# A change to a kernel

A Trainium2 kernel in Tile. Each change is traced through the code before it is run; then its result is given, and at the end why.

## The inputs

From the reference program:

~~~python
kernel_name = 'mk_adj_resnorm_d2_adj_512_1a5dda'
def setup_inputs(seed: int = 0):
    np.random.seed(seed)
    _w = jnp.asarray
    def _rec_inputs():
        import jax
        import jax.numpy as jnp
        _gk = jax.random.key(seed)
        x = 7.22e-05 + 1 * jax.random.normal(jax.random.fold_in(_gk, 1), (128, 128, 512), jnp.float32)
        _w = (1.0 + jnp.arange(128, dtype=jnp.float32)) ** -0.5
        _w = _w / _w.mean()
        _pij = jnp.clip(0.03125 * _w[:, None] * _w[None, :], 0.0, 1.0)
        _a = jax.random.uniform(jax.random.fold_in(_gk, 2), (128, 128, 128)) < _pij
        adj = _a.astype(jnp.int32)
        return x, adj
    x, adj = _rec_inputs()
    def _L0_gnn_setup():
        import jax, jax.numpy as jnp
        import numpy as np
        EMBED_DIM = 512
        N_HEADS = 8
        HEAD_DIM = EMBED_DIM // N_HEADS
        NEG_INF = -1000000000.0
        key = jax.random.key(seed)
        ks = jax.random.split(key, 10)
        bs, n_agents = (64, 256)
        inputs = jax.random.normal(ks[0], (bs, n_agents, EMBED_DIM), dtype=jnp.float32)
        adj = jax.random.randint(ks[1], (bs, n_agents, n_agents), 0, 2, dtype=jnp.int32)
        s = 1.0 / np.sqrt(EMBED_DIM)
        Wq = jax.random.normal(ks[2], (EMBED_DIM, EMBED_DIM), dtype=jnp.float32) * s
        Wk = jax.random.normal(ks[3], (EMBED_DIM, EMBED_DIM), dtype=jnp.float32) * s
        Wv = jax.random.normal(ks[4], (EMBED_DIM, EMBED_DIM), dtype=jnp.float32) * s
        Wo = jax.random.normal(ks[5], (EMBED_DIM, EMBED_DIM), dtype=jnp.float32) * s
        bq = jnp.zeros((EMBED_DIM,), jnp.float32)
        bk = jnp.zeros((EMBED_DIM,), jnp.float32)
        bv = jnp.zeros((EMBED_DIM,), jnp.float32)
        bo = jnp.zeros((EMBED_DIM,), jnp.float32)
        return {'inputs': inputs, 'adj': adj, 'Wq': Wq, 'bq': bq, 'Wk': Wk, 'bk': bk, 'Wv': Wv, 'bv': bv, 'Wo': Wo, 'bo': bo}
    _L0_gnn_all = _L0_gnn_setup()
    _L0_gnn_in = {k: v for k, v in _L0_gnn_all.items() if k in ('Wq', 'bq', 'Wk', 'bk', 'Wv', 'bv', 'Wo', 'bo', )}
    del _L0_gnn_all
    def _L1_gnn_setup():
        import jax, jax.numpy as jnp
        import numpy as np
        ALPHA = 0.2
        MASK_VAL = -1000000000.0
        key = jax.random.key(seed)
        k1, k2, k3, k4 = jax.random.split(key, 4)
        B, N, F_in, F_out = (8, 2048, 512, 512)
        h = jax.random.normal(k1, (B, N, F_in), dtype=jnp.float32)
        adj = jax.random.randint(k2, (B, N, N), 0, 2, dtype=jnp.int32)
        def xavier(k, shape, gain=1.414):
            fan_in, fan_out = (shape[0], shape[1])
            bound = gain * np.sqrt(6.0 / (fan_in + fan_out))
            return jax.random.uniform(k, shape, jnp.float32, -bound, bound)
        W = xavier(k3, (F_in, F_out))
        a = xavier(k4, (2 * F_out, 1))
        return {'h': h, 'adj': adj, 'W': W, 'a': a}
    _L1_gnn_all = _L1_gnn_setup()
    _L1_gnn_in = {k: v for k, v in _L1_gnn_all.items() if k in ('W', 'a', )}
    del _L1_gnn_all
    return {
        "x": x,
        "adj": adj,
        "L0_gnn_Wq": _L0_gnn_in["Wq"],
        "L0_gnn_bq": _L0_gnn_in["bq"],
        "L0_gnn_Wk": _L0_gnn_in["Wk"],
        "L0_gnn_bk": _L0_gnn_in["bk"],
        "L0_gnn_Wv": _L0_gnn_in["Wv"],
        "L0_gnn_bv": _L0_gnn_in["bv"],
        "L0_gnn_Wo": _L0_gnn_in["Wo"],
        "L0_gnn_bo": _L0_gnn_in["bo"],
        "L1_gnn_W": _L1_gnn_in["W"],
        "L1_gnn_a": _L1_gnn_in["a"],
    }
~~~

## The kernel

This version passes the check below.

~~~python
from contextlib import ExitStack
import concourse.bass as bass
import concourse.tile as tile
from concourse import mybir
from concourse.masks import make_identity
from concourse._compat import with_exitstack
F32 = mybir.dt.float32
I32 = mybir.dt.int32
AF = mybir.ActivationFunctionType
ALU = mybir.AluOpType
AX = mybir.AxisListType
N_BATCH = 128
@with_exitstack
def tile_two_graph_layers(ctx: ExitStack, tc: tile.TileContext, x, adj, wq, bq, wk, bk, wv, bv, wo, bo, w, a, out,
                          n_batch=N_BATCH):
    nc = tc.nc
    P = 128
    D = x.shape[2]
    NC = D // P
    H = 8
    DH = D // H
    G = 4
    NG = n_batch // G
    NEG = -1.0e9
    EPS = 1e-5
    ALPHA = 0.2
    const = ctx.enter_context(tc.tile_pool(name="const", bufs=1))
    two = ctx.enter_context(tc.tile_pool(name="two", bufs=2))
    small = ctx.enter_context(tc.tile_pool(name="small", bufs=4))
    ps_big = ctx.enter_context(tc.tile_pool(name="ps_big", bufs=2, space=bass.MemoryType.PSUM))
    ps = ctx.enter_context(tc.tile_pool(name="ps", bufs=4, space=bass.MemoryType.PSUM))
    X, ADJ, MASK, XT, QT, KT, V, PR, PRT, OT, X1, EI, EJ, AT, RI, ATT, ZT = ({} for _ in range(17))
    def load(g):
        X[g] = two.tile([P, G, D], F32, tag="x", name=f"x_{g}", bufs=4)
        ADJ[g] = two.tile([P, G, P], I32, tag="adj", name=f"adj_{g}", bufs=4)
        b0 = g * G
        if g == 0:
            for i in range(G):
                nc.sync.dma_start(X[g][:, i, :], x[i])
        else:
            nc.sync.dma_start(X[g], x[b0:b0 + G].rearrange("b n d -> n b d"))
        nc.sync.dma_start(ADJ[g], adj[b0:b0 + G].rearrange("b n m -> n b m"))
    load(0)
    ident = const.tile([P, P], F32, tag="ident", name="ident")
    make_identity(nc, ident)
    half = const.tile([P, 1], F32, tag="half", name="half")
    nc.gpsimd.memset(half, -0.5)
    def load_weight(src, name, queue):
        t = const.tile([P, NC, D], F32, tag=name, name=name)
        for c in range(NC):
            queue.dma_start(t[:, c, :], src[c * P:(c + 1) * P, :])
        return t
    def per_partition(src, name):
        t = const.tile([P, NC], F32, tag=name, name=name)
        nc.gpsimd.dma_start(t, src.rearrange("(c p) -> p c", p=P))
        return t
    def on_all_partitions(src, offset, name):
        t = const.tile([P, D], F32, tag=name, name=name)
        nc.gpsimd.dma_start(t, bass.AP(tensor=src.tensor, offset=src.offset + offset, ap=[[0, P], [1, D]]))
        return t
    wq_sb = load_weight(wq, "wq", nc.scalar)
    wk_sb = load_weight(wk, "wk", nc.sync)
    wv_sb = load_weight(wv, "wv", nc.scalar)
    wo_sb = load_weight(wo, "wo", nc.sync)
    w_sb = load_weight(w, "w", nc.sync)
    bq_sb = per_partition(bq, "bq")
    bk_sb = per_partition(bk, "bk")
    bv_bc = on_all_partitions(bv, 0, "bv")
    bo_bc = on_all_partitions(bo, 0, "bo")
    qscale = 1.0 / DH ** 0.5
    bqs = const.tile([P, NC], F32, tag="bqs", name="bqs")
    nc.vector.tensor_scalar_mul(bqs, bq_sb, qscale)
    def layer_norm(dst, src, name):
        st = small.tile([P, nc.vector.BN_STATS_DIM], F32, tag="st", name=f"st_{name}")
        mv = small.tile([P, nc.vector.BN_AGGR_DIM], F32, tag="mv", name=f"mv_{name}")
        rstd = small.tile([P, 1], F32, tag="rstd", name=f"rstd_{name}")
        nc.vector.bn_stats(st, src)
        nc.vector.bn_aggr(mv, st)
        nc.gpsimd.tensor_scalar(rstd, mv[:, 1:2], EPS, None, op0=ALU.add)
        nc.gpsimd.tensor_tensor(rstd, rstd, half, op=ALU.pow)
        nc.vector.tensor_scalar(dst, src, mv[:, 0:1], rstd, op0=ALU.subtract, op1=ALU.mult)
    wa_bc = []
    def fold_a_into_w():
        for s in range(2):
            a_bc = two.tile([P, D], F32, tag="o", name=f"a_bc{s}")
            nc.gpsimd.dma_start(a_bc, bass.AP(tensor=a.tensor, offset=a.offset + s * D, ap=[[0, P], [1, D]]))
            wa = const.tile([P, NC], F32, tag=f"wa{s}", name=f"wa{s}")
            for c in range(NC):
                scr = two.tile([P, D], F32, tag="y", name=f"wa_scr{s}_{c}")
                nc.vector.scalar_tensor_tensor(scr, w_sb[:, c, :], 1.0, a_bc, op0=ALU.mult, op1=ALU.mult,
                                               accum_out=wa[:, c:c + 1])
            rep = two.tile([P, NC, P], F32, tag="scr", name=f"wa_rep{s}")
            nc.vector.tensor_copy(rep, wa.unsqueeze(2).to_broadcast([P, NC, P]))
            p = ps.tile([P, NC, P], F32, tag="ps", name=f"pwa{s}")
            for c in range(NC):
                nc.tensor.transpose(p[:, c, :], rep[:, c, :], ident)
            t = const.tile([P, D], F32, tag=f"wa_bc{s}", name=f"wa_bc{s}")
            nc.vector.tensor_copy(t, p.rearrange("p c k -> p (c k)"))
            wa_bc.append(t)
    def x_transpose(b):
        g, i = divmod(b, G)
        if i == 0:
            MASK[g] = two.tile([P, G, P], I32, tag="mask", name=f"mask_{g}", bufs=3)
            nc.vector.tensor_scalar(MASK[g], ADJ[g], 0.0, None, op0=ALU.is_gt)
            XT[g] = two.tile([P, NC, G, P], F32, tag="xT", name=f"xT_{g}")
        p = ps.tile([P, NC, P], F32, tag="ps", name=f"pxT_{b}")
        for c in range(NC):
            nc.tensor.transpose(p[:, c, :], X[g][:, i, c * P:(c + 1) * P], ident)
        nc.vector.tensor_copy(XT[g][:, :, i, :], p)
    def heads_on_partitions(g, f, store, w_t, bias, scale, name):
        if f == 0:
            store[g] = two.tile([P, NC, G, P], F32, tag=name, name=f"{name}_{g}")
        p = ps.tile([P, G, P], F32, tag="ps", name=f"p{name}_{g}_{f}")
        for c in range(NC):
            nc.tensor.matmul(p, w_t[:, c, f * P:(f + 1) * P], XT[g][:, c, :, :],
                             start=(c == 0), stop=(c == NC - 1))
        nc.scalar.activation(store[g][:, f, :, :], p, AF.Identity, bias=bias[:, f:f + 1], scale=scale)
    def values(b):
        g, i = divmod(b, G)
        p = ps.tile([P, D], F32, tag="ps", name=f"pv_{b}")
        for c in range(NC):
            nc.tensor.matmul(p, XT[g][:, c, i, :], wv_sb[:, c, :], start=(c == 0), stop=(c == NC - 1))
        V[b] = two.tile([P, D], F32, tag="v", name=f"v_{b}", bufs=6)
        nc.vector.tensor_add(V[b], p, bv_bc)
    def attention_weights(b):
        g, i = divmod(b, G)
        s = ps_big.tile([P, 2, H // 2, P], F32, tag="big", name=f"s_{b}")
        for hp in range(H // 2):
            for j in range(2):
                r = slice(j * DH, (j + 1) * DH)
                nc.tensor.matmul(s[:, j, hp, :], QT[g][r, hp, i, :], KT[g][r, hp, i, :], start=True, stop=True)
        pr = two.tile([P, H, P], F32, tag="pr", name=f"pr_{b}")
        nc.gpsimd.memset(pr, NEG)
        nc.vector.copy_predicated(pr, MASK[g][:, i, :].unsqueeze(1).to_broadcast([P, H, P]),
                                  s.rearrange("p j h k -> p (j h) k"))
        nmax = small.tile([P, H], F32, tag="nmax", name=f"nmax_{b}")
        nc.vector.tensor_reduce(nmax, pr, AX.X, ALU.max, negate=True)
        tot = small.tile([P, H], F32, tag="tot", name=f"tot_{b}")
        for h in range(H):
            nc.scalar.activation(pr[:, h, :], pr[:, h, :], AF.Exp, bias=nmax[:, h:h + 1], scale=1.0,
                                 accum_out=tot[:, h:h + 1])
        nc.vector.reciprocal(tot, tot)
        nc.gpsimd.tensor_tensor(pr, pr, tot.unsqueeze(2).to_broadcast([P, H, P]), op=ALU.mult)
        PR[b] = pr
    def attention_weights_t(b):
        pr = PR.pop(b)
        pT = ps_big.tile([P, 2, H // 2, P], F32, tag="big", name=f"ppT_{b}")
        for j in range(2):
            for hp in range(H // 2):
                nc.tensor.transpose(pT[:, j, hp, :], pr[:, j * (H // 2) + hp, :], ident)
        PRT[b] = two.tile([P, 2, H // 2, P], F32, tag="prT", name=f"prT_{b}")
        nc.scalar.copy(PRT[b], pT)
    def attention_values(b):
        prT, v = PRT.pop(b), V.pop(b)
        po = ps.tile([P, H // 2, P], F32, tag="ps", name=f"po_{b}")
        for hp in range(H // 2):
            for j in range(2):
                h = 2 * hp + j
                nc.tensor.matmul(po[j * DH:(j + 1) * DH, hp, :], v[:, h * DH:(h + 1) * DH], prT[:, j, hp, :],
                                 start=True, stop=True)
        OT[b] = two.tile([P, H // 2, P], F32, tag="oT", name=f"oT_{b}")
        nc.scalar.copy(OT[b], po)
    def attention_output(b):
        g, i = divmod(b, G)
        oT = OT.pop(b)
        py = ps.tile([P, D], F32, tag="ps", name=f"py_{b}")
        for c in range(NC):
            nc.tensor.matmul(py, oT[:, c, :], wo_sb[:, c, :], start=(c == 0), stop=(c == NC - 1))
        o = two.tile([P, D], F32, tag="o", name=f"o_{b}")
        nc.vector.tensor_add(o, py, bo_bc)
        nc.vector.scalar_tensor_tensor(o, o, 0.0, X[g][:, i, :], op0=ALU.max, op1=ALU.add)
        X1[b] = two.tile([P, D], F32, tag="x1", name=f"x1_{b}", bufs=4)
        layer_norm(X1[b], o, f"0_{b}")
        for s, store in ((1, EJ), (0, EI)):
            store[b] = small.tile([P, 1], F32, tag=f"e{s}", name=f"e{s}_{b}")
            scr = two.tile([P, D], F32, tag="scr", name=f"scr{s}_{b}")
            nc.vector.scalar_tensor_tensor(scr, X1[b], 1.0, wa_bc[s], op0=ALU.mult, op1=ALU.mult,
                                           accum_out=store[b])
    def graph_weights(b):
        g, i = divmod(b, G)
        pj = ps.tile([P, P], F32, tag="ps", name=f"pj_{b}")
        nc.tensor.transpose(pj, EJ.pop(b).to_broadcast([P, P]), ident)
        e = two.tile([P, P], F32, tag="e", name=f"e_{b}")
        nc.vector.tensor_scalar(e, pj, EI.pop(b), None, op0=ALU.add)
        nc.vector.scalar_tensor_tensor(e, e, ALPHA, e, op0=ALU.mult, op1=ALU.max)
        at = two.tile([P, P], F32, tag="at", name=f"at_{b}")
        nc.gpsimd.memset(at, NEG)
        nc.vector.copy_predicated(at, ADJ[g][:, i, :], e)
        nmax = small.tile([P, 1], F32, tag="nmax1", name=f"nmax1_{b}")
        nc.vector.tensor_reduce(nmax, at, AX.X, ALU.max, negate=True)
        tot = small.tile([P, 1], F32, tag="tot1", name=f"tot1_{b}")
        nc.scalar.activation(at, at, AF.Exp, bias=nmax, scale=1.0, accum_out=tot)
        RI[b] = small.tile([P, 1], F32, tag="ri", name=f"ri_{b}")
        nc.vector.reciprocal(RI[b], tot)
        AT[b] = at
    def graph_weights_t(b):
        p = ps.tile([P, P], F32, tag="ps", name=f"pat_{b}")
        nc.tensor.transpose(p, AT.pop(b), ident)
        ATT[b] = two.tile([P, P], F32, tag="attT", name=f"attT_{b}")
        nc.vector.tensor_copy(ATT[b], p)
    def graph_mix(b):
        attT = ATT.pop(b)
        p = ps.tile([P, NC, P], F32, tag="ps", name=f"pz_{b}")
        for c in range(NC):
            nc.tensor.matmul(p[:, c, :], X1[b][:, c * P:(c + 1) * P], attT, start=True, stop=True)
        ZT[b] = two.tile([P, NC, P], F32, tag="zT", name=f"zT_{b}")
        nc.scalar.copy(ZT[b], p)
    def graph_output(b):
        zT = ZT.pop(b)
        p = ps.tile([P, D], F32, tag="ps", name=f"ph_{b}")
        for c in range(NC):
            nc.tensor.matmul(p, zT[:, c, :], w_sb[:, c, :], start=(c == 0), stop=(c == NC - 1))
        r = RI.pop(b)
        t = two.tile([P, D], F32, tag="t", name=f"t_{b}")
        nc.scalar.activation(t, p, AF.Exp, scale=r)
        nc.gpsimd.tensor_scalar(t, t, 1.0, -1.0, op0=ALU.min, op1=ALU.add)
        y = two.tile([P, D], F32, tag="y", name=f"y_{b}")
        nc.vector.scalar_tensor_tensor(y, p, r, t, op0=ALU.mult, op1=ALU.max)
        nc.gpsimd.tensor_tensor(y, y, X1.pop(b), op=ALU.add)
        layer_norm(y, y, f"1_{b}")
        nc.sync.dma_start(out[b], y)
    def slot(t):
        def at(stage, b):
            if 0 <= b < n_batch:
                stage(b)
        i = t % G
        g = t // G + 1
        projecting = 0 <= g < NG
        if i == 0 and 0 < g + 2 < NG:
            load(g + 2)
        at(graph_output, t - 3)
        at(attention_weights, t)
        at(attention_weights_t, t - 1)
        at(x_transpose, t + 2 * G)
        at(graph_weights, t - 2)
        if projecting:
            heads_on_partitions(g, i, QT, wq_sb, bqs, qscale, "qT")
        at(attention_values, t - 1)
        if projecting:
            heads_on_partitions(g, i, KT, wk_sb, bk_sb, 1.0, "kT")
        at(graph_weights_t, t - 2)
        at(attention_output, t - 1)
        at(graph_mix, t - 2)
        if projecting:
            values(t + G)
    with tc.manual_schedule(engines={mybir.EngineType.PE}):
        for t in range(-2 * G, n_batch + 3):
            if t == -1:
                fold_a_into_w()
            slot(t)
_INS = ["x", "adj", "L0_gnn_Wq", "L0_gnn_bq", "L0_gnn_Wk", "L0_gnn_bk", "L0_gnn_Wv", "L0_gnn_bv", "L0_gnn_Wo",
        "L0_gnn_bo", "L1_gnn_W", "L1_gnn_a"]
def kernel(**inputs):
    import numpy as _np
    import concourse.bacc as _bacc
    from concourse.bass_utils import run_bass_kernel_spmd as _run
    nc = _bacc.Bacc("TRN2", target_bir_lowering=False, num_devices=1)
    arrays, args = {}, []
    for name in _INS:
        v = _np.ascontiguousarray(inputs[name])
        arrays[f"in_{name}_dram"] = v
        args.append(nc.dram_tensor(f"in_{name}_dram", v.shape, mybir.dt.from_np(v.dtype), kind="ExternalInput").ap())
    shape = arrays["in_x_dram"].shape
    args.append(nc.dram_tensor("out_0_dram", shape, F32, kind="ExternalOutput").ap())
    with tile.TileContext(nc) as tc:
        tile_two_graph_layers(tc, *args)
    r = _run(nc, [arrays], core_ids=[0])
    return r.results[0]["out_0_dram"]
~~~

## The check

Each version is built for the chip and then run in the instruction-level simulator with its race detector on. The run must end, and the outputs must be finite and agree with the reference within bounds. A version can fail by a data race, a semaphore race, a deadlock, NaN or inf, wrong values, a read of memory that it has not written, or a refusal by the build. The simulator fills memory that was never written with NaN and refuses most reads of bytes that still belong to an earlier tile. Tile gives a tile its slot at its first write; tiles of one tag take their slots in the order in which the code first writes them, while other ready work may be reordered; a deadlock over slots is found when the kernel is built.

## Change 1, to the kernel above

~~~diff
--- before.py
+++ after.py
@@ -19,235 +19,411 @@
     NC = D // P
     H = 8
     DH = D // H
-    G = 4
-    NG = n_batch // G
+    HALF = D // 2
+    n_pair = n_batch // 2
     NEG = -1.0e9
     EPS = 1e-5
     ALPHA = 0.2
     const = ctx.enter_context(tc.tile_pool(name="const", bufs=1))
-    two = ctx.enter_context(tc.tile_pool(name="two", bufs=2))
+    work = ctx.enter_context(tc.tile_pool(name="work", bufs=2))
     small = ctx.enter_context(tc.tile_pool(name="small", bufs=4))
-    ps_big = ctx.enter_context(tc.tile_pool(name="ps_big", bufs=2, space=bass.MemoryType.PSUM))
-    ps = ctx.enter_context(tc.tile_pool(name="ps", bufs=4, space=bass.MemoryType.PSUM))
-    X, ADJ, MASK, XT, QT, KT, V, PR, PRT, OT, X1, EI, EJ, AT, RI, ATT, ZT = ({} for _ in range(17))
-    def load(g):
-        X[g] = two.tile([P, G, D], F32, tag="x", name=f"x_{g}", bufs=4)
-        ADJ[g] = two.tile([P, G, P], I32, tag="adj", name=f"adj_{g}", bufs=4)
-        b0 = g * G
-        if g == 0:
-            for i in range(G):
-                nc.sync.dma_start(X[g][:, i, :], x[i])
-        else:
-            nc.sync.dma_start(X[g], x[b0:b0 + G].rearrange("b n d -> n b d"))
-        nc.sync.dma_start(ADJ[g], adj[b0:b0 + G].rearrange("b n m -> n b m"))
+    ps_att = ctx.enter_context(tc.tile_pool(name="ps_att", bufs=1, space=bass.MemoryType.PSUM))
+    ps_acc = ctx.enter_context(tc.tile_pool(name="ps_acc", bufs=1, space=bass.MemoryType.PSUM))
+    ps = ctx.enter_context(tc.tile_pool(name="ps", bufs=3, space=bass.MemoryType.PSUM))
+    order = [("s", 0, .9), ("qk", 0, 1.75), ("qk", 1, 1.75), ("s", 1, .9), ("qk", 2, 1.75), ("qk", 3, 1.75),
+             ("pj", 0, .11), ("pj", 1, .11), ("qk", 4, 1.75), ("ppT", 0, .9), ("qk", 5, 1.75), ("pat", 0, .11),
+             ("pat", 1, .11), ("po", 0, 1.2), ("qk", 6, 1.75), ("zT", 0, .88), ("zT", 1, .88), ("ppT", 1, .9),
+             ("v", 0, .86), ("v", 1, .86), ("v", 2, .86), ("po", 1, 1.2), ("v", 3, .86), ("v", 4, .86),
+             ("v", 5, .86), ("v", 6, .86)] + [("w", j, .86) for j in range(7)] + [("xT", 0, .45), ("xT", 1, .45)] + \
+            [("o", j, .86) for j in range(7)]
+    lag = dict(xT=-2, qk=-1, v=-1, s=0, ppT=0, po=0, o=0, pj=1, pat=1, zT=1, w=1)
+    ends, clock = {}, 0.0
+    for name, j, took in order:
+        clock += took
+        ends[name, j] = clock
+    period = clock + 1.0
+    events = []
+    def at(name, j, p, delay, fn, *args):
+        events.append(((p + lag[name]) * period + ends[name, j] + delay, len(events), fn, args))
+    X, ADJ, MASK, XT, QK, V, PR, PRT, OT, X1, EI, EJ, AT, RI, ATT, ZT, Y = ({} for _ in range(17))
+    MV, RSTD, NMAX, TOT, BL, LX, LO, LZ, ST = ({} for _ in range(9))
+    def load(p):
+        X[p] = work.tile([P, 2, D], F32, tag="x", name=f"x_{p}", bufs=4)
+        ADJ[p] = work.tile([P, 2, P], I32, tag="adj", name=f"adj_{p}", bufs=5)
+        for i in range(2):
+            nc.sync.dma_start(X[p][:, i, :], x[2 * p + i])
+        nc.sync.dma_start(ADJ[p], adj[2 * p:2 * p + 2].rearrange("b n m -> n b m"))
     load(0)
     ident = const.tile([P, P], F32, tag="ident", name="ident")
     make_identity(nc, ident)
     half = const.tile([P, 1], F32, tag="half", name="half")
     nc.gpsimd.memset(half, -0.5)
-    def load_weight(src, name, queue):
-        t = const.tile([P, NC, D], F32, tag=name, name=name)
-        for c in range(NC):
-            queue.dma_start(t[:, c, :], src[c * P:(c + 1) * P, :])
-        return t
+    def block_weight(name, width):
+        return const.tile([P, 7, 2, width], F32, tag=name, name=name)
+    def load_block(t, k, queue, src, rows, cols):
+        for c in range(2):
+            queue.dma_start(t[:, k, c, :], src[rows * HALF + c * P:rows * HALF + (c + 1) * P, cols])
+    def weight_sums(t, eng):
+        b11, b21, b22, t1, t2, t3, t4 = (t[:, k, :, :] for k in range(7))
+        eng.tensor_tensor(t1, t3, b11, op=ALU.subtract)
+        eng.tensor_tensor(t2, b22, t1, op=ALU.subtract)
+        eng.tensor_tensor(t3, b22, t3, op=ALU.subtract)
+        eng.tensor_tensor(t4, b21, t2, op=ALU.subtract)
+    PRODUCTS = (("A", 0, 0), ("B", 5, 4), ("A", 1, 1), ("B", 6, 5), ("C", 4, 3), ("B", 3, 6), ("C", 7, 2))
+    LAST = (2, 5, 6)
+    def left_sums(tag, name, a, b, where):
+        s = work.tile([P, 4, 2, P], F32, tag=tag, name=f"{tag}_{name}", bufs=1)
+        a11, a12, a21, a22 = a[:, 0:2, :], a[:, 2:4, :], b[:, 0:2, :], b[:, 2:4, :]
+        where.tensor_tensor(s[:, 0], a21, a22, op=ALU.add)
+        where.tensor_tensor(s[:, 1], s[:, 0], a11, op=ALU.subtract)
+        where.tensor_tensor(s[:, 2], a11, a21, op=ALU.subtract)
+        where.tensor_tensor(s[:, 3], a12, s[:, 1], op=ALU.subtract)
+        return [a11, a12, a21, a22, s[:, 0], s[:, 1], s[:, 2], s[:, 3]]
     def per_partition(src, name):
         t = const.tile([P, NC], F32, tag=name, name=name)
         nc.gpsimd.dma_start(t, src.rearrange("(c p) -> p c", p=P))
         return t
-    def on_all_partitions(src, offset, name):
-        t = const.tile([P, D], F32, tag=name, name=name)
-        nc.gpsimd.dma_start(t, bass.AP(tensor=src.tensor, offset=src.offset + offset, ap=[[0, P], [1, D]]))
-        return t
-    wq_sb = load_weight(wq, "wq", nc.scalar)
-    wk_sb = load_weight(wk, "wk", nc.sync)
-    wv_sb = load_weight(wv, "wv", nc.scalar)
-    wo_sb = load_weight(wo, "wo", nc.sync)
-    w_sb = load_weight(w, "w", nc.sync)
+    everything = slice(0, D)
+    lo, hi = slice(0, HALF), slice(HALF, D)
+    wqk = block_weight("wqk", D)
+    load_block(wqk, 0, nc.scalar, wq, 0, everything)
+    load_block(wqk, 1, nc.scalar, wq, 1, everything)
+    load_block(wqk, 5, nc.sync, wk, 0, everything)
+    load_block(wqk, 2, nc.sync, wk, 1, everything)
+    load(1)
+    wv_b, wo_b, w_b = (block_weight(n, HALF) for n in ("wv", "wo", "w"))
+    for t, src, queue in ((wv_b, wv, nc.scalar), (wo_b, wo, nc.sync), (w_b, w, nc.sync)):
+        load_block(t, 0, queue, src, 0, lo)
+        load_block(t, 5, queue, src, 0, hi)
+        load_block(t, 1, queue, src, 1, lo)
+        load_block(t, 2, queue, src, 1, hi)
     bq_sb = per_partition(bq, "bq")
     bk_sb = per_partition(bk, "bk")
-    bv_bc = on_all_partitions(bv, 0, "bv")
-    bo_bc = on_all_partitions(bo, 0, "bo")
+    bv_sb = per_partition(bv, "bv")
+    bo_bc = const.tile([P, D], F32, tag="bo", name="bo")
+    nc.gpsimd.dma_start(bo_bc, bass.AP(tensor=bo.tensor, offset=bo.offset, ap=[[0, P], [1, D]]))
     qscale = 1.0 / DH ** 0.5
     bqs = const.tile([P, NC], F32, tag="bqs", name="bqs")
     nc.vector.tensor_scalar_mul(bqs, bq_sb, qscale)
-    def layer_norm(dst, src, name):
-        st = small.tile([P, nc.vector.BN_STATS_DIM], F32, tag="st", name=f"st_{name}")
-        mv = small.tile([P, nc.vector.BN_AGGR_DIM], F32, tag="mv", name=f"mv_{name}")
-        rstd = small.tile([P, 1], F32, tag="rstd", name=f"rstd_{name}")
-        nc.vector.bn_stats(st, src)
-        nc.vector.bn_aggr(mv, st)
-        nc.gpsimd.tensor_scalar(rstd, mv[:, 1:2], EPS, None, op0=ALU.add)
-        nc.gpsimd.tensor_tensor(rstd, rstd, half, op=ALU.pow)
-        nc.vector.tensor_scalar(dst, src, mv[:, 0:1], rstd, op0=ALU.subtract, op1=ALU.mult)
+    for k in range(2):
+        nc.vector.tensor_scalar_mul(wqk[:, k, :, :], wqk[:, k, :, :], qscale)
     wa_bc = []
     def fold_a_into_w():
         for s in range(2):
-            a_bc = two.tile([P, D], F32, tag="o", name=f"a_bc{s}")
+            a_bc = work.tile([P, D], F32, tag="t", name=f"a_bc{s}")
             nc.gpsimd.dma_start(a_bc, bass.AP(tensor=a.tensor, offset=a.offset + s * D, ap=[[0, P], [1, D]]))
-            wa = const.tile([P, NC], F32, tag=f"wa{s}", name=f"wa{s}")
+            wa = const.tile([P, 2, NC], F32, tag=f"wa{s}", name=f"wa{s}")
             for c in range(NC):
-                scr = two.tile([P, D], F32, tag="y", name=f"wa_scr{s}_{c}")
-                nc.vector.scalar_tensor_tensor(scr, w_sb[:, c, :], 1.0, a_bc, op0=ALU.mult, op1=ALU.mult,
-                                               accum_out=wa[:, c:c + 1])
-            rep = two.tile([P, NC, P], F32, tag="scr", name=f"wa_rep{s}")
-            nc.vector.tensor_copy(rep, wa.unsqueeze(2).to_broadcast([P, NC, P]))
+                for f in range(2):
+                    scr = work.tile([P, HALF], F32, tag="scr", name=f"wa_scr{s}_{c}_{f}", bufs=1)
+                    blk = ((0, 5), (1, 2))[c // 2][f]
+                    nc.vector.scalar_tensor_tensor(scr, w_b[:, blk, c % 2, :], 1.0, a_bc[:, f * HALF:(f + 1) * HALF],
+                                                   op0=ALU.mult, op1=ALU.mult, accum_out=wa[:, f, c:c + 1])
+            nc.vector.tensor_add(wa[:, 0, :], wa[:, 0, :], wa[:, 1, :])
+            rep = work.tile([P, NC, P], F32, tag="y", name=f"wa_rep{s}", bufs=3)
+            nc.vector.tensor_copy(rep, wa[:, 0, :].unsqueeze(2).to_broadcast([P, NC, P]))
             p = ps.tile([P, NC, P], F32, tag="ps", name=f"pwa{s}")
             for c in range(NC):
                 nc.tensor.transpose(p[:, c, :], rep[:, c, :], ident)
             t = const.tile([P, D], F32, tag=f"wa_bc{s}", name=f"wa_bc{s}")
             nc.vector.tensor_copy(t, p.rearrange("p c k -> p (c k)"))
             wa_bc.append(t)
-    def x_transpose(b):
-        g, i = divmod(b, G)
+    class Blocks:
+        def __init__(self, tag, name, width):
+            self.tag, self.name, self.width, self.bank = tag, name, width, {}
+        def psum(self, bank):
+            if bank not in self.bank:
+                self.bank[bank] = ps_acc.tile([P, self.width], F32, tag=f"acc{bank}", name=f"p{bank}{self.tag}_{self.name}")
+            return self.bank[bank]
+        def tile(self, what, bufs=1):
+            return work.tile([P, self.width], F32, tag=f"{what}{self.width}", name=f"{what}{self.tag}_{self.name}", bufs=bufs)
+    def rows_product(blk, weight, left, j):
+        bank, a_i, b_i = PRODUCTS[j]
+        first = bank not in blk.bank
+        out = blk.psum(bank)
+        for c in range(2):
+            nc.tensor.matmul(out, left[a_i][:, c, :], weight[:, b_i, c, :], start=first and c == 0,
+                             stop=j in LAST and c == 1, skip_group_check=True)
+    def columns_product(blk, weight, left, j):
+        bank, a_i, b_i = PRODUCTS[j]
+        first = bank not in blk.bank
+        out = blk.psum(bank)
+        for f in range(NC):
+            for c in range(2):
+                nc.tensor.matmul(out[:, f * P:(f + 1) * P], weight[:, b_i, c, f * P:(f + 1) * P], left[a_i][:, c, :],
+                                 start=first and f == 0 and c == 0,
+                                 stop=j in LAST and f == NC - 1 and c == 1, skip_group_check=True)
+    def layer_norm_stats(key, src):
+        st = small.tile([P, nc.vector.BN_STATS_DIM], F32, tag="st", name=f"st_{key}")
+        MV[key] = small.tile([P, nc.vector.BN_AGGR_DIM], F32, tag="mv", name=f"mv_{key}")
+        RSTD[key] = small.tile([P, 1], F32, tag="rstd", name=f"rstd_{key}")
+        nc.vector.bn_stats(st, src)
+        nc.vector.bn_aggr(MV[key], st)
+        nc.gpsimd.tensor_scalar(RSTD[key], MV[key][:, 1:2], EPS, None, op0=ALU.add)
+        nc.gpsimd.tensor_tensor(RSTD[key], RSTD[key], half, op=ALU.pow)
+    def layer_norm_apply(key, dst, src):
+        nc.vector.tensor_scalar(dst, src, MV.pop(key)[:, 0:1], RSTD.pop(key), op0=ALU.subtract, op1=ALU.mult)
+    def x_transpose(p, i):
         if i == 0:
-            MASK[g] = two.tile([P, G, P], I32, tag="mask", name=f"mask_{g}", bufs=3)
-            nc.vector.tensor_scalar(MASK[g], ADJ[g], 0.0, None, op0=ALU.is_gt)
-            XT[g] = two.tile([P, NC, G, P], F32, tag="xT", name=f"xT_{g}")
-        p = ps.tile([P, NC, P], F32, tag="ps", name=f"pxT_{b}")
+            XT[p] = [work.tile([P, NC, P], F32, tag=f"xT{j}", name=f"xT_{2 * p + j}", bufs=1) for j in range(2)]
+        ST[p, i] = ps.tile([P, NC, P], F32, tag="ps", name=f"pxT_{2 * p + i}")
         for c in range(NC):
-            nc.tensor.transpose(p[:, c, :], X[g][:, i, c * P:(c + 1) * P], ident)
-        nc.vector.tensor_copy(XT[g][:, :, i, :], p)
-    def heads_on_partitions(g, f, store, w_t, bias, scale, name):
-        if f == 0:
-            store[g] = two.tile([P, NC, G, P], F32, tag=name, name=f"{name}_{g}")
-        p = ps.tile([P, G, P], F32, tag="ps", name=f"p{name}_{g}_{f}")
-        for c in range(NC):
-            nc.tensor.matmul(p, w_t[:, c, f * P:(f + 1) * P], XT[g][:, c, :, :],
-                             start=(c == 0), stop=(c == NC - 1))
-        nc.scalar.activation(store[g][:, f, :, :], p, AF.Identity, bias=bias[:, f:f + 1], scale=scale)
-    def values(b):
-        g, i = divmod(b, G)
-        p = ps.tile([P, D], F32, tag="ps", name=f"pv_{b}")
-        for c in range(NC):
-            nc.tensor.matmul(p, XT[g][:, c, i, :], wv_sb[:, c, :], start=(c == 0), stop=(c == NC - 1))
-        V[b] = two.tile([P, D], F32, tag="v", name=f"v_{b}", bufs=6)
-        nc.vector.tensor_add(V[b], p, bv_bc)
-    def attention_weights(b):
-        g, i = divmod(b, G)
-        s = ps_big.tile([P, 2, H // 2, P], F32, tag="big", name=f"s_{b}")
+            nc.tensor.transpose(ST[p, i][:, c, :], X[p][:, i, c * P:(c + 1) * P], ident)
+    def x_transpose_out(p, i):
+        nc.scalar.copy(XT[p][i], ST.pop((p, i)))
+    def x_sums(p):
+        LX[p] = left_sums("sx", p, XT[p][0], XT[p][1], nc.gpsimd)
+    def qk_product(p, j):
+        if j == 0:
+            BL["qk", p] = Blocks("qk", p, D)
+        columns_product(BL["qk", p], wqk, LX[p], j)
+    def with_bias(dst, src, bias):
+        for f in range(NC):
+            nc.scalar.activation(dst[:, f * P:(f + 1) * P], src[:, f * P:(f + 1) * P], AF.Identity,
+                                 bias=bias[:, f:f + 1], scale=1.0)
+    def qk_p1(p):
+        b = BL["qk", p]
+        b.e1k, b.e1q = b.tile("e1a"), b.tile("e1b")
+        with_bias(b.e1k, b.bank["A"], bk_sb)
+        with_bias(b.e1q, b.bank["A"], bqs)
+    def qk_p6(p):
+        b = BL["qk", p]
+        b.u2 = b.tile("u2")
+        nc.vector.tensor_add(b.u2, b.bank["B"], b.e1k)
+    def qk_c11(p):
+        b = BL["qk", p]
+        for i in range(2):
+            for m in "qk":
+                QK[m, 2 * p + i] = work.tile([P, D], F32, tag=f"{m}T{i}", name=f"{m}T_{2 * p + i}", bufs=1)
+        with_bias(QK["q", 2 * p], b.bank["A"], bqs)
+    def qk_p7(p):
+        b = BL["qk", p]
+        b.u3 = b.tile("u3")
+        nc.vector.tensor_add(b.u3, b.bank["B"], b.e1k)
+    def qk_c22(p):
+        b = BL["qk", p]
+        nc.vector.tensor_add(QK["k", 2 * p + 1], b.bank["C"], b.u3)
+    def qk_c21(p):
+        b = BL["qk", p]
+        nc.vector.tensor_add(QK["q", 2 * p + 1], b.bank["B"], b.e1q)
+    def qk_c12(p):
+        b = BL.pop(("qk", p))
+        nc.vector.tensor_add(QK["k", 2 * p], b.bank["C"], b.u2)
+    def half_product(tag, p, j):
+        if j == 0:
+            BL[tag, p] = Blocks(tag, p, HALF)
+        weight, left = dict(v=(wv_b, LX), o=(wo_b, LO), w=(w_b, LZ))[tag]
+        rows_product(BL[tag, p], weight, left[p], j)
+    def half_p1(tag, p):
+        b = BL[tag, p]
+        b.e1l = b.tile("e1a")
+        b.e1r = b.e1l
+        if tag == "o":
+            b.e1r = b.tile("e1b")
+            nc.vector.tensor_add(b.e1r, b.bank["A"], bo_bc[:, hi])
+            nc.vector.tensor_add(b.e1l, b.bank["A"], bo_bc[:, lo])
+        else:
+            nc.scalar.copy(b.e1l, b.bank["A"])
+    def half_p6(tag, p):
+        b = BL[tag, p]
+        b.u2 = b.tile("u2")
+        nc.vector.tensor_add(b.u2, b.bank["B"], b.e1r)
+    def half_c11(tag, p):
+        b = BL[tag, p]
+        store, bufs = dict(v=(V, 2), o=(X1, 2), w=(Y, 1))[tag]
+        for i in range(2):
+            store[2 * p + i] = work.tile([P, D], F32, tag=f"c{tag}{i}", name=f"c{tag}_{2 * p + i}", bufs=bufs)
+        b.out = store
+        if tag == "o":
+            nc.vector.tensor_add(store[2 * p][:, lo], b.bank["A"], bo_bc[:, lo])
+        else:
+            nc.scalar.copy(store[2 * p][:, lo], b.bank["A"])
+    def half_p7(tag, p):
+        b = BL[tag, p]
+        b.u3 = b.tile("u3")
+        nc.vector.tensor_add(b.u3, b.bank["B"], b.e1r)
+    def half_c22(tag, p):
+        b = BL[tag, p]
+        nc.vector.tensor_add(b.out[2 * p + 1][:, hi], b.bank["C"], b.u3)
+    def half_c21(tag, p):
+        b = BL[tag, p]
+        nc.vector.tensor_add(b.out[2 * p + 1][:, lo], b.bank["B"], b.e1l)
+    def half_c12(tag, p):
+        b = BL.pop((tag, p))
+        nc.vector.tensor_add(b.out[2 * p][:, hi], b.bank["C"], b.u2)
+    def logits(p, i):
+        b = 2 * p + i
+        q, k = (QK[m, b].rearrange("r (h n) -> r h n", n=P) for m in "qk")
+        ST["s", b] = ps_att.tile([P, 2, H // 2, P], F32, tag="att", name=f"s_{b}")
         for hp in range(H // 2):
             for j in range(2):
                 r = slice(j * DH, (j + 1) * DH)
-                nc.tensor.matmul(s[:, j, hp, :], QT[g][r, hp, i, :], KT[g][r, hp, i, :], start=True, stop=True)
-        pr = two.tile([P, H, P], F32, tag="pr", name=f"pr_{b}")
-        nc.gpsimd.memset(pr, NEG)
-        nc.vector.copy_predicated(pr, MASK[g][:, i, :].unsqueeze(1).to_broadcast([P, H, P]),
-                                  s.rearrange("p j h k -> p (j h) k"))
-        nmax = small.tile([P, H], F32, tag="nmax", name=f"nmax_{b}")
-        nc.vector.tensor_reduce(nmax, pr, AX.X, ALU.max, negate=True)
-        tot = small.tile([P, H], F32, tag="tot", name=f"tot_{b}")
+                nc.tensor.matmul(ST["s", b][:, j, hp, :], q[r, hp, :], k[r, hp, :], start=True, stop=True)
+    def mask(p):
+        MASK[p] = work.tile([P, 2, P], I32, tag="mask", name=f"mask_{p}")
+        nc.vector.tensor_scalar(MASK[p], ADJ[p], 0.0, None, op0=ALU.is_gt)
+    def fill_logits(b):
+        PR[b] = work.tile([P, H, P], F32, tag="pr", name=f"pr_{b}")
+        nc.gpsimd.memset(PR[b], NEG)
+    def mask_logits(p, i):
+        b = 2 * p + i
+        nc.vector.copy_predicated(PR[b], MASK[p][:, i, :].unsqueeze(1).to_broadcast([P, H, P]),
+                                  ST.pop(("s", b)).rearrange("p j h k -> p (j h) k"))
+    def max_logits(b):
+        NMAX[b] = small.tile([P, H], F32, tag="nmax", name=f"nmax_{b}")
+        nc.vector.tensor_reduce(NMAX[b], PR[b], AX.X, ALU.max, negate=True)
+    def exp_logits(b):
+        TOT[b] = small.tile([P, H], F32, tag="tot", name=f"tot_{b}")
+        nmax = NMAX.pop(b)
         for h in range(H):
-            nc.scalar.activation(pr[:, h, :], pr[:, h, :], AF.Exp, bias=nmax[:, h:h + 1], scale=1.0,
-                                 accum_out=tot[:, h:h + 1])
+            nc.scalar.activation(PR[b][:, h, :], PR[b][:, h, :], AF.Exp, bias=nmax[:, h:h + 1], scale=1.0,
+                                 accum_out=TOT[b][:, h:h + 1])
+    def norm_logits(b):
+        tot = TOT.pop(b)
         nc.vector.reciprocal(tot, tot)
-        nc.gpsimd.tensor_tensor(pr, pr, tot.unsqueeze(2).to_broadcast([P, H, P]), op=ALU.mult)
-        PR[b] = pr
-    def attention_weights_t(b):
+        nc.gpsimd.tensor_tensor(PR[b], PR[b], tot.unsqueeze(2).to_broadcast([P, H, P]), op=ALU.mult)
+    def weights_t(b):
         pr = PR.pop(b)
-        pT = ps_big.tile([P, 2, H // 2, P], F32, tag="big", name=f"ppT_{b}")
+        ST["pT", b] = ps_att.tile([P, 2, H // 2, P], F32, tag="att", name=f"ppT_{b}")
         for j in range(2):
             for hp in range(H // 2):
-                nc.tensor.transpose(pT[:, j, hp, :], pr[:, j * (H // 2) + hp, :], ident)
-        PRT[b] = two.tile([P, 2, H // 2, P], F32, tag="prT", name=f"prT_{b}")
-        nc.scalar.copy(PRT[b], pT)
-    def attention_values(b):
+                nc.tensor.transpose(ST["pT", b][:, j, hp, :], pr[:, j * (H // 2) + hp, :], ident)
+    def weights_t_out(b):
+        PRT[b] = work.tile([P, 2, H // 2, P], F32, tag="prT", name=f"prT_{b}")
+        nc.scalar.copy(PRT[b], ST.pop(("pT", b)))
+    def mix_values(b):
         prT, v = PRT.pop(b), V.pop(b)
-        po = ps.tile([P, H // 2, P], F32, tag="ps", name=f"po_{b}")
+        ST["o", b] = ps.tile([P, H // 2, P], F32, tag="ps", name=f"po_{b}")
         for hp in range(H // 2):
             for j in range(2):
                 h = 2 * hp + j
-                nc.tensor.matmul(po[j * DH:(j + 1) * DH, hp, :], v[:, h * DH:(h + 1) * DH], prT[:, j, hp, :],
+                nc.tensor.matmul(ST["o", b][j * DH:(j + 1) * DH, hp, :], v[:, h * DH:(h + 1) * DH], prT[:, j, hp, :],
                                  start=True, stop=True)
-        OT[b] = two.tile([P, H // 2, P], F32, tag="oT", name=f"oT_{b}")
-        nc.scalar.copy(OT[b], po)
-    def attention_output(b):
-        g, i = divmod(b, G)
-        oT = OT.pop(b)
-        py = ps.tile([P, D], F32, tag="ps", name=f"py_{b}")
-        for c in range(NC):
-            nc.tensor.matmul(py, oT[:, c, :], wo_sb[:, c, :], start=(c == 0), stop=(c == NC - 1))
-        o = two.tile([P, D], F32, tag="o", name=f"o_{b}")
-        nc.vector.tensor_add(o, py, bo_bc)
-        nc.vector.scalar_tensor_tensor(o, o, 0.0, X[g][:, i, :], op0=ALU.max, op1=ALU.add)
-        X1[b] = two.tile([P, D], F32, tag="x1", name=f"x1_{b}", bufs=4)
-        layer_norm(X1[b], o, f"0_{b}")
+    def mix_values_out(p, i):
+        b = 2 * p + i
+        OT[b] = work.tile([P, NC, P], F32, tag=f"oT{i}", name=f"oT_{b}", bufs=1)
+        po = ST.pop(("o", b))
+        for f in range(NC):
+            nc.scalar.activation(OT[b][:, f, :], po[:, f, :], AF.Identity, bias=bv_sb[:, f:f + 1], scale=1.0)
+    def o_sums(p):
+        LO[p] = left_sums("so", p, OT.pop(2 * p), OT.pop(2 * p + 1), nc.gpsimd)
+    def residual0(p, i):
+        b = 2 * p + i
+        nc.vector.scalar_tensor_tensor(X1[b], X1[b], 0.0, X[p][:, i, :], op0=ALU.max, op1=ALU.add)
+        layer_norm_stats(f"0_{b}", X1[b])
+    def norm0(b):
+        layer_norm_apply(f"0_{b}", X1[b], X1[b])
+    def edge_terms(b):
         for s, store in ((1, EJ), (0, EI)):
             store[b] = small.tile([P, 1], F32, tag=f"e{s}", name=f"e{s}_{b}")
-            scr = two.tile([P, D], F32, tag="scr", name=f"scr{s}_{b}")
+            scr = work.tile([P, D], F32, tag="scr", name=f"scr{s}_{b}", bufs=1)
             nc.vector.scalar_tensor_tensor(scr, X1[b], 1.0, wa_bc[s], op0=ALU.mult, op1=ALU.mult,
                                            accum_out=store[b])
-    def graph_weights(b):
-        g, i = divmod(b, G)
-        pj = ps.tile([P, P], F32, tag="ps", name=f"pj_{b}")
-        nc.tensor.transpose(pj, EJ.pop(b).to_broadcast([P, P]), ident)
-        e = two.tile([P, P], F32, tag="e", name=f"e_{b}")
-        nc.vector.tensor_scalar(e, pj, EI.pop(b), None, op0=ALU.add)
+    def edge_row(b):
+        ST["j", b] = ps.tile([P, P], F32, tag="ps", name=f"pj_{b}")
+        nc.tensor.transpose(ST["j", b], EJ.pop(b).to_broadcast([P, P]), ident)
+    def fill_edges(b):
+        AT[b] = work.tile([P, P], F32, tag="at", name=f"at_{b}")
+        nc.gpsimd.memset(AT[b], NEG)
+    def edge_logits(p, i):
+        b = 2 * p + i
+        e = work.tile([P, P], F32, tag="e", name=f"e_{b}")
+        nc.vector.tensor_scalar(e, ST.pop(("j", b)), EI.pop(b), None, op0=ALU.add)
         nc.vector.scalar_tensor_tensor(e, e, ALPHA, e, op0=ALU.mult, op1=ALU.max)
-        at = two.tile([P, P], F32, tag="at", name=f"at_{b}")
-        nc.gpsimd.memset(at, NEG)
-        nc.vector.copy_predicated(at, ADJ[g][:, i, :], e)
-        nmax = small.tile([P, 1], F32, tag="nmax1", name=f"nmax1_{b}")
-        nc.vector.tensor_reduce(nmax, at, AX.X, ALU.max, negate=True)
-        tot = small.tile([P, 1], F32, tag="tot1", name=f"tot1_{b}")
-        nc.scalar.activation(at, at, AF.Exp, bias=nmax, scale=1.0, accum_out=tot)
+        nc.vector.copy_predicated(AT[b], ADJ[p][:, i, :], e)
+        NMAX["e", b] = small.tile([P, 1], F32, tag="nmax1", name=f"nmax1_{b}")
+        nc.vector.tensor_reduce(NMAX["e", b], AT[b], AX.X, ALU.max, negate=True)
+    def edge_exp(b):
+        TOT["e", b] = small.tile([P, 1], F32, tag="tot1", name=f"tot1_{b}")
+        nc.scalar.activation(AT[b], AT[b], AF.Exp, bias=NMAX.pop(("e", b)), scale=1.0, accum_out=TOT["e", b])
+    def edge_norm(b):
         RI[b] = small.tile([P, 1], F32, tag="ri", name=f"ri_{b}")
-        nc.vector.reciprocal(RI[b], tot)
-        AT[b] = at
-    def graph_weights_t(b):
-        p = ps.tile([P, P], F32, tag="ps", name=f"pat_{b}")
-        nc.tensor.transpose(p, AT.pop(b), ident)
-        ATT[b] = two.tile([P, P], F32, tag="attT", name=f"attT_{b}")
-        nc.vector.tensor_copy(ATT[b], p)
-    def graph_mix(b):
+        nc.vector.reciprocal(RI[b], TOT.pop(("e", b)))
+    def edges_t(b):
+        ST["at", b] = ps.tile([P, P], F32, tag="ps", name=f"pat_{b}")
+        nc.tensor.transpose(ST["at", b], AT.pop(b), ident)
+    def edges_t_out(b):
+        ATT[b] = work.tile([P, P], F32, tag="attT", name=f"attT_{b}")
+        nc.scalar.copy(ATT[b], ST.pop(("at", b)))
+    def mix_nodes(b):
         attT = ATT.pop(b)
-        p = ps.tile([P, NC, P], F32, tag="ps", name=f"pz_{b}")
+        ST["z", b] = ps.tile([P, NC, P], F32, tag="ps", name=f"pz_{b}")
         for c in range(NC):
-            nc.tensor.matmul(p[:, c, :], X1[b][:, c * P:(c + 1) * P], attT, start=True, stop=True)
-        ZT[b] = two.tile([P, NC, P], F32, tag="zT", name=f"zT_{b}")
-        nc.scalar.copy(ZT[b], p)
-    def graph_output(b):
-        zT = ZT.pop(b)
-        p = ps.tile([P, D], F32, tag="ps", name=f"ph_{b}")
-        for c in range(NC):
-            nc.tensor.matmul(p, zT[:, c, :], w_sb[:, c, :], start=(c == 0), stop=(c == NC - 1))
-        r = RI.pop(b)
-        t = two.tile([P, D], F32, tag="t", name=f"t_{b}")
-        nc.scalar.activation(t, p, AF.Exp, scale=r)
+            nc.tensor.matmul(ST["z", b][:, c, :], X1[b][:, c * P:(c + 1) * P], attT, start=True, stop=True)
+    def mix_nodes_out(p, i):
+        b = 2 * p + i
+        ZT[b] = work.tile([P, NC, P], F32, tag=f"zT{i}", name=f"zT_{b}", bufs=1)
+        nc.scalar.copy(ZT[b], ST.pop(("z", b)))
+    def z_sums(p):
+        LZ[p] = left_sums("sz", p, ZT.pop(2 * p), ZT.pop(2 * p + 1), nc.gpsimd)
+    def elu_exp(b):
+        t = work.tile([P, D], F32, tag="t", name=f"t_{b}")
+        ST["t", b] = t
+        nc.scalar.activation(t, Y[b], AF.Exp, scale=RI[b])
         nc.gpsimd.tensor_scalar(t, t, 1.0, -1.0, op0=ALU.min, op1=ALU.add)
-        y = two.tile([P, D], F32, tag="y", name=f"y_{b}")
-        nc.vector.scalar_tensor_tensor(y, p, r, t, op0=ALU.mult, op1=ALU.max)
-        nc.gpsimd.tensor_tensor(y, y, X1.pop(b), op=ALU.add)
-        layer_norm(y, y, f"1_{b}")
+    def elu_residual(b):
+        nc.vector.scalar_tensor_tensor(Y[b], Y[b], RI.pop(b), ST.pop(("t", b)), op0=ALU.mult, op1=ALU.max)
+        nc.gpsimd.tensor_tensor(Y[b], Y[b], X1.pop(b), op=ALU.add)
+    def stats1(b):
+        layer_norm_stats(f"1_{b}", Y[b])
+    def finish(b):
+        y = Y.pop(b)
+        layer_norm_apply(f"1_{b}", y, y)
         nc.sync.dma_start(out[b], y)
-    def slot(t):
-        def at(stage, b):
-            if 0 <= b < n_batch:
-                stage(b)
-        i = t % G
-        g = t // G + 1
-        projecting = 0 <= g < NG
-        if i == 0 and 0 < g + 2 < NG:
-            load(g + 2)
-        at(graph_output, t - 3)
-        at(attention_weights, t)
-        at(attention_weights_t, t - 1)
-        at(x_transpose, t + 2 * G)
-        at(graph_weights, t - 2)
-        if projecting:
-            heads_on_partitions(g, i, QT, wq_sb, bqs, qscale, "qT")
-        at(attention_values, t - 1)
-        if projecting:
-            heads_on_partitions(g, i, KT, wk_sb, bk_sb, 1.0, "kT")
-        at(graph_weights_t, t - 2)
-        at(attention_output, t - 1)
-        at(graph_mix, t - 2)
-        if projecting:
-            values(t + G)
-    with tc.manual_schedule(engines={mybir.EngineType.PE}):
-        for t in range(-2 * G, n_batch + 3):
-            if t == -1:
-                fold_a_into_w()
-            slot(t)
+    for p in range(n_pair):
+        if p > 1:
+            at("xT", 0, p, -1.6 * period, load, p)
+        at("xT", 0, p, 0, x_transpose, p, 0)
+        at("xT", 1, p, 0, x_transpose, p, 1)
+        at("xT", 0, p, .3, x_transpose_out, p, 0)
+        at("xT", 1, p, .3, x_transpose_out, p, 1)
+        at("xT", 1, p, 1.2, x_sums, p)
+        for j in range(7):
+            at("qk", j, p, 0, qk_product, p, j)
+        for j, fn in enumerate((qk_p1, qk_p6, qk_c11, qk_p7, qk_c22, qk_c21, qk_c12)):
+            at("qk", j, p, .1, fn, p)
+        at("s", 0, p, -3, mask, p)
+        for i in range(2):
+            b = 2 * p + i
+            at("s", i, p, 0, logits, p, i)
+            at("s", i, p, -4, fill_logits, b)
+            at("s", i, p, .1, mask_logits, p, i)
+            at("s", i, p, 1.4, max_logits, b)
+            at("s", i, p, 2.7, exp_logits, b)
+            at("s", i, p, 6.2, norm_logits, b)
+            at("ppT", i, p, 0, weights_t, b)
+            at("ppT", i, p, .1, weights_t_out, b)
+            at("po", i, p, 0, mix_values, b)
+            at("po", i, p, .1, mix_values_out, p, i)
+            at("pj", i, p, 0, edge_row, b)
+            at("pj", i, p, -2, fill_edges, b)
+            at("pj", i, p, .1, edge_logits, p, i)
+            at("pj", i, p, 1.5, edge_exp, b)
+            at("pj", i, p, 2.1, edge_norm, b)
+            at("pat", i, p, 0, edges_t, b)
+            at("pat", i, p, .1, edges_t_out, b)
+            at("zT", i, p, 0, mix_nodes, b)
+            at("zT", i, p, .1, mix_nodes_out, p, i)
+            late = 3.5 * (1 - i)
+            at("o", 6, p, .6 + late, residual0, p, i)
+            at("o", 6, p, 2.6 + late, norm0, b)
+            at("o", 6, p, 3.2 + late, edge_terms, b)
+            at("w", 6, p, .6 + late, elu_exp, b)
+            at("w", 6, p, 3.3 + late, elu_residual, b)
+            at("w", 6, p, 5.4 + late, stats1, b)
+            at("w", 6, p, 7.4 + late, finish, b)
+        at("po", 1, p, .8, o_sums, p)
+        at("zT", 1, p, .8, z_sums, p)
+        for tag in "vow":
+            for j, fn in enumerate((half_p1, half_p6, half_c11, half_p7, half_c22, half_c21, half_c12)):
+                at(tag, j, p, 0, half_product, tag, p, j)
+                at(tag, j, p, .1, fn, tag, p)
+    at("qk", 6, 0, 0, fold_a_into_w)
+    engines = {mybir.EngineType.PE, mybir.EngineType.DVE, mybir.EngineType.Activation, mybir.EngineType.Pool,
+               mybir.EngineType.SP}
+    with tc.manual_schedule(engines=engines):
+        for _, _, fn, args in sorted(events, key=lambda e: e[:2]):
+            fn(*args)
 _INS = ["x", "adj", "L0_gnn_Wq", "L0_gnn_bq", "L0_gnn_Wk", "L0_gnn_bk", "L0_gnn_Wv", "L0_gnn_bv", "L0_gnn_Wo",
         "L0_gnn_bo", "L1_gnn_W", "L1_gnn_a"]
 def kernel(**inputs):
~~~

### Trace

1. Diff in order.
 - Constants: G and NG go; `HALF = 256` and `n_pair = 64` come.
 - Pools: `work` (bufs 2), `small` (4), `ps_att` (1), `ps_acc` (1), `ps` (3).
 - `order`/`lag`/`ends`/`at`: build a time-sorted event list.
 - `load(p)`: tags x (4 slots), adj (5).
 - `block_weight`: tiles [P, 7, 2, width]. `load_block` fills one k index.
 - `weight_sums(t, eng)`: writes indices 3, 4, 5, 6 of a weight tile.
 - `PRODUCTS`, `left_sums`: seven products, four left-side sums in tags sx, so, sz.
 - Setup: loads indices 0, 1, 2, 5 of wqk, wv, wo, w; biases; scales wqk indices 0 and 1.
 - `fold_a_into_w`: reads w_b indices 0, 5, 1, 2.
 - `Blocks`, `rows_product`, `columns_product`: PSUM tags accA, accB, accC.
 - Evacuation functions for qk, v, o and w, then the attention and graph stages split into small functions.
 - Event registration, and a manual schedule over all five engines.

2. PSUM space. `att` is 2*4*128*4 = 4096 bytes, 2 banks; accA, accB and accC take 3; `ps` takes 3 slots of one bank. The total is 8 of 8, which fits.

3. SBUF space. Weights: 7*2*512*4 = 28672 plus 3*14336 = 43008, giving 71680. Other constants add about 7 KB. Work: x 16384, adj 5120, the three sums 12288, t 4096, scr 2048, y 6144, xT 4096, the 512-wide e1a/e1b/u2/u3 8192, the 256-wide ones 4096, q/k 8192, cv 8192, co 8192, cw 4096, mask 2048, pr 8192, prT 8192, oT 4096, zT 4096, at/e/attT 3072, in all 120832. Small tiles add about 1.3 KB. The sum is near 201 KB in decimal units against about 212,800 usable bytes, more than 5 KiB clear.

4. Slot order. Does a new tile come before the last reader of its predecessor? The steps in `order` add to 39.41, so the period is 40.41.
 - x: load p+4 falls at 40.41p + 49.1; the last reader, `residual0(p, 0)`, falls at 40.41p + 39.41 + 4.1 = 43.5. It is earlier.
 - adj: load p+5 is at +89.5; `edge_logits` reads near +48.
 - qT0: `qk_c11(p+1)` is at +7.15, and `logits(p, 1)` at +5.3.
 - att: `mask_logits` comes .1 after `logits`, and `weights_t_out` .1 after the transposes, before the next user.
 - accA: the qk bank is last read by `qk_c11`, before v product 0. accB and accC are last read at qk 5 and 6, before v products 1 and 4.
 - cw: the next first write is at +109.9 for p+1, and the late `finish` is near +83.8.
 No slot cycle appears in these counts, including the last pair, which has no successor.

5. Accumulation bits. For `columns_product` with j = 0, `start` is true only at f == 0, c == 0. That clears the bank's bits; columns of f = 1..3 find clear bits and overwrite, c = 1 adds. The Trainium skill's PSUM page describes exactly this: one clearing matmul per bank, and later groups on disjoint columns overwrite. Products 2 onward on A keep accumulating onto it. This is sound.

6. Left operands. For p = 0, `x_transpose_out` writes XT[0][0] and XT[0][1], and `x_sums` at +1.2 writes all four indices of sx: s[:, 0], s[:, 1], s[:, 2], s[:, 3]. Each is written before its use in `left`. GpSimd reads SBUF only here. Closed by the four `where.tensor_tensor` lines.

7. Right operands. Who writes each weight index before PRODUCTS reads it? The table's b_i in order are 0, 4, 1, 5, 6, 3, 2.
 - wqk index 0: `load_block(wqk, 0, nc.scalar, wq, 0, everything)`, then scaled.
 - index 1: the next `load_block`, then scaled.
 - index 5: `load_block(wqk, 5, nc.sync, wk, 0, everything)`, holding b12.
 - index 2: `load_block(wqk, 2, nc.sync, wk, 1, everything)`.
 - indices 3, 4, 6 (t1, t2, t4): the only writer is `weight_sums`, by `eng.tensor_tensor(t1, ...)`, `t2` and `t4`.

8. Is `weight_sums` ever called? After its definition, the setup runs the loads, the biases, `tensor_scalar_mul(bqs, ...)` and the loop `for k in range(2)` over wqk, and then comes `wa_bc = []`. `fold_a_into_w` does not call it. The events list holds load, transposes, sums of x, o and z, products, evacuations and `at("qk", 6, 0, 0, fold_a_into_w)`; none names `weight_sums`. The hunk runs without a gap from `D // P` to `_INS`, so no hidden line holds a call.

9. First trip: `qk_product(0, 0)` reads wqk[:, 0], valid. `qk_product(0, 1)` takes ("B", 5, 4): `weight[:, b_i, c, f * P:(f + 1) * P]` with b_i = 4 is wqk[:, 4, 0, 0:128], bytes nothing has written. The tile itself has a slot from its first DMA, so the build need not object; the simulator finds NaN fill under the matmul's stationary operand. This happens on every schedule.

10. Further trips: product 4 reads index 6 and product 5 reads index 3, also unwritten. Product 3 reads index 5 as b12 where the scheme wants t3 = b22 - b12, so that value would be wrong too. The v, o and w tiles have the same three empty indices.

11. Other operands, briefly. `fold_a_into_w` reads w_b indices 0, 5, 1, 2, all loaded and raw. The VectorE additions that read `b.bank[...]` take one PSUM operand each, with an SBUF partner. GpSimd gets no PSUM tile. `half_p1` reads bo_bc from a GpSimd DMA, ordered by Tile.

12. Weighing: space, slots and bits close. The certain fault is the second qk product of pair 0 reading wqk index 4 before any write. NaN in outputs would only follow from that same read, and wrong values come after it. The forecast is a failure by a read of never-written memory.

Verdict before the run: it reads memory that it has not written, or goes out of bounds (chance of passing: 2 in 100).

### Result

The version read memory that it had not written, or went out of bounds.

~~~text
RuntimeError: Attempt to read data for sbuf tensor wqk_85 (id: 10) accessed memory that's uninitialized
~~~

## Trying a fix

Steps 8 and 9 found it: `wqk_85` is the `wqk` tile, read at index 4 because `weight_sums` is never called. All four weights need the call: `wqk` after its scaling, and `w_b` only after `fold_a_into_w` has read the raw index 5, which `t3` overwrites.

~~~diff
--- before.py
+++ after.py
@@ -108,4 +108,7 @@
     for k in range(2):
         nc.vector.tensor_scalar_mul(wqk[:, k, :, :], wqk[:, k, :, :], qscale)
+    weight_sums(wqk, nc.vector)
+    weight_sums(wv_b, nc.gpsimd)
+    weight_sums(wo_b, nc.gpsimd)
     wa_bc = []
     def fold_a_into_w():
@@ -129,4 +132,5 @@
             nc.vector.tensor_copy(t, p.rearrange("p c k -> p (c k)"))
             wa_bc.append(t)
+        weight_sums(w_b, nc.gpsimd)
     class Blocks:
         def __init__(self, tag, name, width):
~~~

The calls fill indices 3, 4 and 6 and turn index 5 from b12 into b22 - b12 before any product. The sign of `t4` suits the adding bank B. No tile is added, so space stays. The `w_b` sums wait only for earlier VectorE reads, and its first product comes two periods later, so no cycle arises. What remains is a fault in the long rewrite that the refused read hid, or rounding beyond the bounds. Chance of passing: 87 in 100.

The patched version passed the check.

The pass confirms that the missing sums were the fault, and that the refused read hid no other that the check finds; the patched version was not run on a chip. The patch cures it, keeping the seven-product scheme. No run tested a call alone. One forecast detail is false: "wait only for earlier VectorE reads". The `w_b` sums also depend on the DMAs that load indices 0, 1, 2 and 5.

## Why change 1 failed

The rule that decides the case comes from the check and the code: a tile with some blocks written is still unwritten in the others, so each block must be written before its first read. Before the change, `load_weight` filled every chunk `c` that the matmuls took, and no derived block existed.

A chip would compute wrong values, by the code (not run): the matmuls would take whatever bytes SBUF held, and product 3 would use raw b12 where the scheme needs b22 - b12.

The trace in hindsight. Steps 7 to 9 decided it, but step 7 lists the b_i in a false order. `PRODUCTS` gives 0, 4, 1, 5, 3, 6, 2. Step 10 repeats the slip: `("C", 4, 3)` and `("B", 3, 6)` make product 4 read block 3 and product 5 read block 6, not 6 and 3. Both blocks are unwritten, so the conclusion stands.

Two details of step 4 are false. "`edge_logits` reads near +48": 40.41 + 8.91 + .1 is 49.42, and 49.53 for the second. "qT0: ... `logits(p, 1)` at +5.3": the reader of qT0 is `logits(p, 0)` at +.9. Both conclusions stand. The period 40.41, the 120832 bytes and the eight PSUM banks recount correctly. The patched version adds no tile, and its pass bears out the trace on space and slots.

To carry over. When a change stores derived blocks beside loaded ones in one tile, list the writer of every block index the products read, and check that the helper that computes them is called before the first of those reads and after any reader that needs the raw block it overwrites.
